# Cross-attention kernel: broadcast row maxima moved from SBUF to a score bank of PSUM, with the tail's PSUM banks reassigned

A Trainium2 kernel in raw Bass, reviewed for correctness before it was run.

## The reference

~~~python
import numpy as np
import jax
import jax.numpy as jnp
def _softmax(x, axis=-1):
    return jax.nn.softmax(x, axis=axis)
def _gelu(x):
    return jax.nn.gelu(x, approximate=True)
def _silu(x):
    return jax.nn.silu(x)
def _sigmoid(x):
    return jax.nn.sigmoid(x)
def _layernorm(x, axis=-1, eps=1e-05):
    m = jnp.mean(x, axis=axis, keepdims=True)
    v = jnp.var(x, axis=axis, keepdims=True)
    return (x - m) / jnp.sqrt(v + eps)
def _scatter_add(tgt, idx, src, axis=0):
    return tgt.at[idx].add(src)
def _segment_sum(src, seg, n):
    return jax.ops.segment_sum(src, seg, n)
kernel_name = 'mk_xattn_seq_d1_seqx_r4_bc1146'
def setup_inputs(seed: int=0):
    np.random.seed(seed)
    _w = jnp.asarray
    def _rec_inputs():
        import jax
        import jax.numpy as jnp
        _rk = jax.random.key(seed)
        x = -0.0003929 + 0.9999 * jax.random.normal(jax.random.fold_in(_rk, 1), (32, 112, 512), jnp.float32)
        _lenS = 112 - jax.random.randint(jax.random.fold_in(_rk, 7), (32,), 0, max(1, 112 // 4) + 1, jnp.int32)
        _lenS2 = 375 - jax.random.randint(jax.random.fold_in(_rk, 8), (32,), 0, max(1, 375 // 4) + 1, jnp.int32)
        _ctx_2048P = jax.random.normal(jax.random.fold_in(_rk, 11), (32, 16, 512), jnp.float32)
        _ctx_2048c = jax.random.dirichlet(jax.random.fold_in(_rk, 511), 0.3 * jnp.ones((16,), jnp.float32), (32, 375))
        _ctx_2048t = jnp.einsum('bsk,bkd->bsd', _ctx_2048c, _ctx_2048P)
        _ctx_2048t = _ctx_2048t * jax.lax.rsqrt(jnp.mean(jnp.square(_ctx_2048t)) + 1e-12) * 0.953939
        ctx_2048 = -8.57375e-05 + 0.999917 * (_ctx_2048t + 0.3 * jax.random.normal(jax.random.fold_in(_rk, 611), (32, 375, 512), jnp.float32))
        _validS = jnp.arange(112)[None, :] < _lenS[:, None]
        _validS2 = jnp.arange(375)[None, :] < _lenS2[:, None]
        _causal = jnp.tril(jnp.ones((112, 112), dtype=bool))
        mask_BxS2_bf1 = jnp.ones((32, 375), dtype=bool)
        return (x, ctx_2048, mask_BxS2_bf1)
    x, ctx_2048, mask_BxS2_bf1 = _rec_inputs()
    def _L0_xattn_setup():
        import jax, jax.numpy as jnp
        import numpy as np
        HIDDEN = 512
        HEADS = 16
        HEAD_DIM = HIDDEN // HEADS
        LN_EPS = 1e-05
        GATE_INIT = 0.5
        def _layer_norm(x, gamma, beta):
            mu = jnp.mean(x, axis=-1, keepdims=True)
            var = jnp.mean(jnp.square(x - mu), axis=-1, keepdims=True)
            return (x - mu) * jax.lax.rsqrt(var + LN_EPS) * gamma + beta
        key = jax.random.key(seed)
        ks = jax.random.split(key, 8)
        B, T_TEXT, T_AUDIO = (4, 512, 375)
        s = 0.02
        return {'hidden_states': jax.random.normal(ks[0], (B, T_TEXT, HIDDEN), jnp.float32), 'audio_kv': jax.random.normal(ks[1], (B, T_AUDIO, HIDDEN), jnp.float32), 'audio_attention_mask': jnp.ones((B, T_AUDIO), dtype=bool), 'Wq': jax.random.normal(ks[2], (HIDDEN, HIDDEN), jnp.float32) * s, 'Wk': jax.random.normal(ks[3], (HIDDEN, HIDDEN), jnp.float32) * s, 'Wv': jax.random.normal(ks[4], (HIDDEN, HIDDEN), jnp.float32) * s, 'Wo': jax.random.normal(ks[5], (HIDDEN, HIDDEN), jnp.float32) * s, 'ln_gamma': jnp.ones((HIDDEN,), jnp.float32), 'ln_beta': jnp.zeros((HIDDEN,), jnp.float32), 'gate': jnp.array([GATE_INIT], jnp.float32)}
    _L0_xattn_all = _L0_xattn_setup()
    _L0_xattn_in = {k: v for k, v in _L0_xattn_all.items() if k in ('Wq', 'Wk', 'Wv', 'Wo', 'ln_gamma', 'ln_beta', 'gate')}
    del _L0_xattn_all
    return {'x': x, 'ctx_2048': ctx_2048, 'mask_BxS2_bf1': mask_BxS2_bf1, 'L0_xattn_Wq': _L0_xattn_in['Wq'], 'L0_xattn_Wk': _L0_xattn_in['Wk'], 'L0_xattn_Wv': _L0_xattn_in['Wv'], 'L0_xattn_Wo': _L0_xattn_in['Wo'], 'L0_xattn_ln_gamma': _L0_xattn_in['ln_gamma'], 'L0_xattn_ln_beta': _L0_xattn_in['ln_beta'], 'L0_xattn_gate': _L0_xattn_in['gate']}
def reference(x, ctx_2048, mask_BxS2_bf1, L0_xattn_Wq, L0_xattn_Wk, L0_xattn_Wv, L0_xattn_Wo, L0_xattn_ln_gamma, L0_xattn_ln_beta, L0_xattn_gate):
    import jax
    import jax.numpy as jnp
    def _L0_xattn_ref(hidden_states, audio_kv, audio_attention_mask, Wq, Wk, Wv, Wo, ln_gamma, ln_beta, gate):
        import jax, jax.numpy as jnp
        import numpy as np
        HIDDEN = 512
        HEADS = 16
        HEAD_DIM = HIDDEN // HEADS
        LN_EPS = 1e-05
        GATE_INIT = 0.5
        def _layer_norm(x, gamma, beta):
            mu = jnp.mean(x, axis=-1, keepdims=True)
            var = jnp.mean(jnp.square(x - mu), axis=-1, keepdims=True)
            return (x - mu) * jax.lax.rsqrt(var + LN_EPS) * gamma + beta
        B, Tt, D = hidden_states.shape
        Ta = audio_kv.shape[1]
        scale = HEAD_DIM ** (-0.5)
        a = _layer_norm(audio_kv, ln_gamma, ln_beta)
        Q = (hidden_states @ Wq.T).reshape(B, Tt, HEADS, HEAD_DIM).transpose(0, 2, 1, 3)
        K = (a @ Wk.T).reshape(B, Ta, HEADS, HEAD_DIM).transpose(0, 2, 1, 3)
        V = (a @ Wv.T).reshape(B, Ta, HEADS, HEAD_DIM).transpose(0, 2, 1, 3)
        scores = jnp.einsum('bhtd,bhsd->bhts', Q, K) * scale
        mask = audio_attention_mask[:, None, None, :]
        scores = jnp.where(mask, scores, jnp.float32(-jnp.inf))
        attn = jax.nn.softmax(scores, axis=-1)
        out = jnp.einsum('bhts,bhsd->bhtd', attn, V)
        out = out.transpose(0, 2, 1, 3).reshape(B, Tt, D)
        out = out @ Wo.T
        return hidden_states + jnp.tanh(gate) * out
    x = _L0_xattn_ref(x, ctx_2048, mask_BxS2_bf1, L0_xattn_Wq, L0_xattn_Wk, L0_xattn_Wv, L0_xattn_Wo, L0_xattn_ln_gamma, L0_xattn_ln_beta, L0_xattn_gate)
    return x
_drawn_inputs = setup_inputs
def setup_inputs(seed=0):
    import zlib
    import numpy as np
    out = dict(_drawn_inputs(seed))
    spreads = {'L0_xattn_ln_gamma': (1.0, 0.6), 'L0_xattn_ln_beta': (0.0, 0.8)}
    factors = {'L0_xattn_Wq': 8.0, 'L0_xattn_Wk': 8.0}
    for name, (base, spread) in spreads.items():
        noise = np.random.default_rng([zlib.crc32(name.encode()), seed]).standard_normal(out[name].shape)
        drawn = base * np.exp(spread * noise) if base else spread * noise
        out[name] = jnp.asarray(drawn.astype(out[name].dtype))
    for name, factor in factors.items():
        out[name] = (out[name] * factor).astype(out[name].dtype)
    return out
~~~

## The kernel before

This version passed the check below.

Parts that the change does not touch are left out, as marked.

~~~python
from contextlib import ExitStack
import concourse.bass as bass
from concourse import mybir
F32 = mybir.dt.float32
F32R = mybir.dt.float32r
U8 = mybir.dt.uint8
ALU = mybir.AluOpType
ACT = mybir.ActivationFunctionType
AX = mybir.AxisListType
B, T, S, D = 32, 112, 375, 512
HEADS, HD = 16, 32
KT = D // 128
HC = 128 // HD
ST, SP_ = 3, 125
SE = S + 1
GB = 4
GROUPS = B // GB
GN = GB * T
SLOTS = B * KT
PAIRS = SLOTS // 2
HT = HC * T
BLK = HT // 32
NB = 6
VB = 3
XB = 4
QB = 3
SCALE = float(HD) ** -0.5
EPS = 1e-5
LOWEST = -3e38
WARM_UP = 7
PASSES = ((0, 0), (0, 1), (1, 0))
def xattn(nc, xT, x, ctx, ctxT, mask, wqT, wkT, wvT, woT, gamma, beta, gate, out, row_max):
    es = ExitStack()
    with es:
        def sb(name, shape, dt=F32):
            return es.enter_context(nc.sbuf_tensor(name, shape, dt))
        def sem(name):
            return es.enter_context(nc.semaphore(name))
        w_kvo = [sb(f"w_{w}", [128, 2, KT, D], F32R) for w in "kvo"]
        wk, wv, wo = w_kvo
        WN = KT * D
        QN = KT * T
        STAGED = 2 * GB * QN
        shared_q = sb("shared_q", [128, STAGED + QB * QN + 4 * WN])
        staged = shared_q[:, 0:STAGED].rearrange("p (g b c t) -> p g b c t", g=2, b=GB, c=KT)
        qT = shared_q[:, STAGED:STAGED + QB * QN].rearrange("p (b c t) -> p b c t", b=QB, c=KT)
        raw0 = STAGED + QB * QN
        raw_k, raw_v, raw_o, raw_q = [
            shared_q[:, raw0 + i * WN:raw0 + (i + 1) * WN].rearrange("p (c n) -> p c n", c=KT)
            for i in (1, 2, 3, 0)]
        prob = shared_q[:, raw0:raw0 + NB * ST * HT].rearrange("p (q j n) -> p q j n", q=NB, j=ST)
        q_kept = nc.dram_tensor("q_kept", (GROUPS, 128, GB * QN), F32, kind="Internal").ap()
        XR = 4 * KT * GN
        shared_r = sb("shared_r", [128, XR], F32R)
        behind_r = nc.sbuf_base
        def cut_r(at, *shape):
# ... lines 57 to 60 left out
            ap = shared_r[:, at:at + n].rearrange(
                f"p ({' '.join(names)}) -> p {' '.join(names)}", **dict(zip(names, shape)))
            return at + n, ap
        at, xr = cut_r(0, 2, 2, KT, GN)
        at, cT = cut_r(0, 2, 2, KT, SE)
        at, oT = cut_r(at, 2, KT, T)
        rest = behind_r - 4 * (XR - at)
        x4 = [nc.alloc_sbuf_tensor_at("x4", [128, HC * ST * BLK], F32, offset=rest),
              sb("x4_odd", [128, HC * ST * BLK])]
        rmax = nc.alloc_sbuf_tensor_at("rmax", [128, 2, ST * BLK], F32,
                                       offset=rest + 4 * HC * ST * BLK)
        sizes = {"v": VB * ST * D, "pv": 8 * T, "den": 4 * T, "kT": 2 * SE, "sum": 2 * HT,
                 "free": 560}
        place, at = {}, 0
        for name, n in sizes.items():
            place[name] = at
            at += n
        shared_f = sb("shared_f", [128, at])
        f_at = nc.sbuf_base - 4 * at
        wq = nc.alloc_sbuf_tensor_at("wq", [128, 2, KT, D], F32R, offset=f_at)
        XRAW = 2 * WN
        def cut_f(name):
            return shared_f[:, place[name]:place[name] + sizes[name]]
        xraw = shared_f[:, XRAW:XRAW + 2 * KT * GN].rearrange("p (g c n) -> p g c n", g=2, c=KT)
        MASK = XRAW + 2 * KT * GN
# ... lines 86 to 88 left out
        pv = cut_f("pv")
        den = cut_f("den")
        kT = cut_f("kT").rearrange("p (q s) -> p q s", q=2)
        psum = cut_f("sum").rearrange("p (q n) -> p q n", q=2)
        rows = sb("rows", [128, ST, D])
        cn = sb("cn", [128, 2 * KT, S])
        xy = sb("xy", [128, XB, D])
        gated = sb("gated", [128, D])
        gbo = sb("gbo", [128, D])
        mean_w = sb("mean_w", [128, 128])
        bv = sb("bv", [128, KT])
        ident = sb("ident", [128, 128])
        ones = sb("ones", [128, HD])
        maskT = sb("maskT", [128, ST, B])
        gam = sb("gam", [128, KT])
        bet = sb("bet", [128, KT])
        gat = sb("gat", [128, 1])
        stats = sb("stats", [128, ST, 6])
        mv = sb("mv", [128, 2, ST, 2])
        half = sb("half", [128, ST])
        vare = sb("vare", [128, ST])
        rs0 = sb("rs0", [128, ST])
        tmp = sb("tmp", [128, ST])
        rstd = sb("rstd", [128, 2, ST])
        top = sb("top", [128, BLK])
        dsum = sb("dsum", [128, BLK])
        rden = sb("rden", [128, BLK])
        spread = sb("spread", [128, HT])
        psum_all = es.enter_context(nc.psum_tensor("banks", [128, 8, 512], F32))
        bank = [psum_all[:, i, :] for i in range(8)]
        KB, VO = 6, 7
        last_bank = {2: (bank[2], bank[3]), 3: (bank[4], bank[5])}
        sum_k, sum_v, sum_b, part = gated, xy[:, 0, :], xy[:, 1, :], gbo
        mean_bank = {"k": bank[3], "v": bank[5]}
        bv_bank, bo_bank = bank[4][:, 0:KT], bank[5]
        ld_const = sem("ld_const")
        ld_w = {w: sem(f"ld_w{w}") for w in "kvo"}
        ld_wq = [sem(f"ld_wq{k}") for k in range(KT)]
        ld_x0 = [sem(f"ld_x0{k}") for k in range(KT)]
        ld_xT = [sem(f"ld_xT{i}") for i in range(2)]
        ld_rows = sem("ld_rows")
        ld_ctx = [sem(f"ld_ctx{i}") for i in range(2 * KT)]
        ld_x = [sem(f"ld_x{i}") for i in range(XB)]
        kept = [sem(f"kept{i}") for i in range(2)]
        ld_q = [sem(f"ld_q{i}") for i in range(QB)]
        ld_mask = sem("ld_mask")
        stored = [sem(f"stored{i}") for i in range(XB)]
        ident_done = sem("ident_done")
        ident_step = sem("ident_step")
        pad_done = sem("pad_done")
        wq_hi = sem("wq_hi")
        wq_done = sem("wq_done")
        x0_hi = sem("x0_hi")
        x0_done = sem("x0_done")
        xr_hi = sem("xr_hi")
        xr_done = sem("xr_done")
        w_hi = {w: sem(f"w_hi_{w}") for w in "kvo"}
        w_done = {w: sem(f"w_done_{w}") for w in "kvo"}
        mean_step = sem("mean_step")
# ... lines 148 to 183 left out
        spread_done = sem("spread_done")
        sub_done = sem("sub_done")
        exp_done = sem("exp_done")
        sum_half = sem("sum_half")
        sum_done = sem("sum_done")
        pv_mm = sem("pv_mm")
        pv_out = sem("pv_out")
        dsum_done = sem("dsum_done")
        rden_done = sem("rden_done")
        rspread_done = sem("rspread_done")
        o_norm = sem("o_norm")
        o_hi = sem("o_hi")
        o_done = sem("o_done")
# ... lines 197 to 209 left out
        wT = {"k": wkT, "v": wvT, "o": woT}
        def need(engine, s, value):
            if value > 0:
                engine.wait_ge(s, value)
        def q_bank(g, m):
            return bank[KT + (m + 2) % KT] if g else bank[m]
        def score_place(n, j):
            r = 3 * (n % 2) + j
            if r < 2:
                return (0, 1, 2, 3), (r, r, r, r)
            if r < 4:
                return (0, 1, 4, 5), (r, r, r - 2, r - 2)
            return (2, 3, 4, 5), (r - 2, r - 2, r - 2, r - 2)
        def score_view(n, j):
            banks, places = score_place(n, j)
            at = [512 * b + T * q for b, q in zip(banks, places)]
            whole = psum_all[0:SP_, 0, 0:T]
            return bass.AP(tensor=whole.tensor, offset=at[0],
                           ap=[whole.ap[0], [at[2] - at[0], 2], [512, 2], [1, T]])
        def whole(b):
            return 0 <= b < B - 1
        def pair(m):
            return 0 <= m < PAIRS
        def last_chunk(k):
            return pv[:, ((B - 1) % 2 * KT + k) * T:((B - 1) % 2 * KT + k + 1) * T]
        def load_ctx(queue, m):
            need(queue, c_done, m - 2 * KT + 1)
            queue.dma_start(cn[:, m % (2 * KT), :], ctxT_v[m // KT, :, m % KT, :]) \
                .then_inc(ld_ctx[m % (2 * KT)], 16)
        def load_rows(queue, c):
            need(queue, stats_done, c)
            for part in (slice(0, 120), slice(120, SP_)):
                queue.dma_start(rows[part, :, :], rows_v[c, part, :, :]).then_inc(ld_rows, 16)
        @block.sync
        def _(sync):
# ... lines 245 to 250 left out
            def load_x(c):
                need(sync, stored[c % XB], c // XB * 16)
                sync.dma_start(xy[0:T, c % XB, :], x[c, :, :]).then_inc(ld_x[c % XB], 16)
            def store(c):
# ... lines 255 to 342 left out
        def _(pool):
# ... lines 344 to 351 left out
            def mask_bias():
                pool.wait_ge(mask_out, 1)
                pool.tensor_scalar(maskT[0:SP_, :, :], maskT[0:SP_, :, :], -1.0, 3e38,
                                   ALU.add, ALU.mult).then_inc(mask_step, 1)
                pool.wait_ge(mask_step, 1)
                pool.tensor_scalar(maskT[0:SP_, :, :], maskT[0:SP_, :, :], 3e38, None, ALU.mult) \
                    .then_inc(mask_step, 1)
                pool.wait_ge(mask_step, 2)
            STEPS = 5
# ... lines 361 to 365 left out
            def row_statistics(c):
                P = SP_
# ... lines 368 to 379 left out
            def products(dst, raw, factor, s_step, s_ready):
                for k in range(KT):
# ... lines 382 to 386 left out
                    if k > 0:
                        pool.wait_ge(s_step, 2 * k)
                        pool.tensor_tensor(dst[:, :], dst[:, :], part[:, :], ALU.add) \
                            .then_inc(s_step if k < KT - 1 else s_ready, 1)
            def context_lo(m):
                p, k = m // KT % 2, m % KT
# ... lines 393 to 458 left out
            sum_chunks(SLOTS - KT)
            sum_chunks(SLOTS - KT + 1)
            result(B - 3)
            add_bias(B - 2)
# ... lines 463 to 465 left out
        def _(act):
# ... lines 467 to 493 left out
            def weight_hi(w, raw, dst):
                for k in range(KT):
                    if w == "o":
                        act.wait_ge(ld_w[w], 16)
                    else:
                        act.wait_ge(centred[w], k + 1)
                    act.activation(dst[:, 0, k, :], raw[:, k, :], ACT.Copy).then_inc(w_hi[w], 1)
# ... lines 501 to 520 left out
            def scores_out(n):
# ... lines 522 to 529 left out
                for j in range(ST):
                    act.activation(prob[0:SP_, n % NB, j, :]
                                   .rearrange("p (a h t) -> p a h t", a=2, h=2),
                                   score_view(n, j), ACT.Identity,
                                   bias=maskT[0:SP_, j, c:c + 1],
                                   scale=rstd[0:SP_, c % 2, j:j + 1]).then_inc(s_out, 1)
            def exponential(n):
                for j in range(ST):
                    act.wait_ge(sub_done, n * ST + j + 1)
                    act.activation(prob[0:SP_, n % NB, j, :], prob[0:SP_, n % NB, j, :],
                                   ACT.Exp, scale=SCALE).then_inc(exp_done, 1)
            def k_out(n):
                act.wait_ge(k_mm, n + 1)
                act.activation(kT[:, n % 2, :], bank[KB][:, 0:SE], ACT.Copy).then_inc(k_done, 1)
            def v_out(c, j, b=VO):
                act.wait_ge(v_mm, c * ST + j + 1)
                if j == 0:
                    act.wait_ge(rstd_done, c + 1)
                act.activation(v_sb[0:SP_, c % VB, j, :], bank[b][0:SP_, :], ACT.Copy,
                               scale=rstd[0:SP_, c % 2, j:j + 1]).then_inc(v_done, 1)
            def high_half(b):
                act.wait_ge(o_norm, b + 1)
                need(act, y_mm, b)
                act.activation(oT[:, 0, :, :].rearrange("p c t -> p (c t)"),
                               pv[:, b % 2 * HT:b % 2 * HT + HT], ACT.Copy).then_inc(o_hi, 1)
            def gated_out(b, at=VO):
                act.wait_ge(y_mm, b + 1)
                need(act, y_done, b)
                act.activation(gated[0:T, :], bank[at][0:T, :], ACT.Copy, scale=gat[0:T, 0:1]) \
                    .then_inc(y_out, 1)
            def last_high(k):
                act.wait_ge(last_norm, k + 1)
                act.activation(oT[:, 0, k, :], last_chunk(k), ACT.Copy).then_inc(last_hi, 1)
            def weighted_out(p, b=KB):
                act.wait_ge(pv_mm, p + 2)
                if p % KT == 0 and p > 0:
# ... lines 566 to 570 left out
                dst = shared_f[:, to_pv:to_pv + 2 * step] \
                    .rearrange("p (a n) -> p a n", a=2)[:, :, 0:2 * T]
                act.activation(dst, bank[b][:, 0:4 * T].rearrange("p (a n) -> p a n", a=2),
                               ACT.Copy).then_inc(pv_out, 2)
            def first_out(m):
                c, odd = divmod(m, 2)
                if not odd:
                    v_out(c, 0)
                elif c < B - 1:
                    v_out(c, 2)
                else:
                    gated_out(c - 3)
            def second_out(m):
# ... lines 584 to 588 left out
            def slot_pair(m):
# ... lines 590 to 594 left out
                if pair(m - 3):
                    weighted_out(2 * m - 6)
                if pair(m - 2):
                    exponential(2 * m - 3)
                if m == PAIRS - 1:
                    exponential(SLOTS - 4)
                if pair(m):
                    scores_out(2 * m)
                if m == PAIRS - 1:
                    exponential(SLOTS - 3)
                if pair(m):
                    scores_out(2 * m + 1)
                if pair(m + 1):
                    k_out(2 * m + 2)
                    first_out(m + 1)
                if m == -1:
                    act.wait_ge(mask_mm, 1)
                    act.activation(maskT[0:SP_, :, :],
                                   bank[3][0:SP_, 0:ST * B].rearrange("p (j b) -> p j b", j=ST),
                                   ACT.Copy).then_inc(mask_out, 1)
                for n in (2 * m + 6, 2 * m + 7):
                    if n < SLOTS:
                        context_hi(n)
                if pair(m + 1):
                    k_out(2 * m + 3)
                if pair(m - 1) and m < PAIRS - 1:
                    exponential(2 * m - 2)
            for m in range(-1, PAIRS):
                slot_pair(m)
            v_out(B - 1, 2)
            weighted_out(SLOTS - 6, 0)
            gated_out(B - 3, KB)
            high_half(B - 2)
            weighted_out(SLOTS - 4, 1)
            exponential(SLOTS - 2)
            gated_out(B - 2)
            exponential(SLOTS - 1)
            for k in range(KT):
                last_high(k)
        @block.vector
        def _(dve):
            def split(src, hi, lo, s_hi, count, s_done):
                dve.tensor_copy(hi, src).then_inc(s_hi, 1)
                dve.wait_ge(s_hi, count)
                dve.tensor_tensor(lo, src, hi.bitcast(F32), ALU.subtract).then_inc(s_done, 1)
            for k in range(KT):
                dve.wait_ge(ld_x0[k], 16)
                dve.tensor_copy(xr[:, 0, 0, k, :], xraw[:, 0, k, :]).then_inc(x0_hi, 1)
                dve.wait_ge(wq_hi, k + 1)
                dve.tensor_tensor(wq[:, 1, k, :], raw_q[:, k, :], wq[:, 0, k, :].bitcast(F32),
                                  ALU.subtract).then_inc(wq_done, 1)
                dve.wait_ge(x0_hi, k + 1)
                dve.tensor_tensor(xr[:, 0, 1, k, :], xraw[:, 0, k, :],
                                  xr[:, 0, 0, k, :].bitcast(F32), ALU.subtract) \
                    .then_inc(x0_done if k < KT - 1 else xr_done, 1)
            def x_group(n):
                i, g = divmod(n, 2)
                dve.wait_ge(ld_xT[g], (i + g) * 16)
                if n > 1:
                    dve.wait_ge(q_mm, (n - 1) * KT)
                split(xraw[:, g, :, :], xr[:, g, 0, :, :], xr[:, g, 1, :, :], xr_hi, n, xr_done)
            def statistics(c):
                dve.wait_ge(ld_rows, (c + 1) * 32)
                need(dve, rstd_done, c - 1)
                need(dve, stats_done, c)
                for j in range(ST):
                    dve.bn_stats(stats[0:SP_, j, :], rows[0:SP_, j, :]).then_inc(bn_step, 1)
                dve.wait_ge(bn_step, (c + 1) * ST)
                for j in range(ST):
                    last = dve.bn_aggr(mv[0:SP_, c % 2, j, :], stats[0:SP_, j, :])
                last.then_inc(stats_done, 1)
            def weight_lo(w, raw, dst):
                for k in range(KT):
                    dve.wait_ge(w_hi[w], k + 1)
                    dve.tensor_tensor(dst[:, 1, k, :], raw[:, k, :], dst[:, 0, k, :].bitcast(F32),
                                      ALU.subtract).then_inc(w_done[w], 1)
            def scaled_sum(w, raw, dst):
                dve.wait_ge(ld_w[w], 16)
                dve.tensor_scalar(dst[:, :], raw[:, 0, :], gam[:, 0:1], None, ALU.mult) \
                    .then_inc(sum_ready[w], 1)
                for k in range(1, KT):
                    dve.wait_ge(sum_ready[w], k)
                    dve.scalar_tensor_tensor(dst[:, :], raw[:, k, :], gam[:, k:k + 1], dst[:, :],
                                             ALU.mult, ALU.add).then_inc(sum_ready[w], 1)
            def centre(w, raw):
                dve.wait_ge(mean_mm[w], 1)
                if w == "v":
                    dve.wait_ge(b_ready, 1)
                for k in range(KT):
                    dve.scalar_tensor_tensor(raw[:, k, :], raw[:, k, :], gam[:, k:k + 1],
                                             mean_bank[w], ALU.mult, ALU.subtract) \
                        .then_inc(centred[w], 1)
            x_group(1)
            statistics(0)
            dve.wait_ge(ld_const, 48)
            scaled_sum("k", raw_k, sum_k)
            x_group(2)
            scaled_sum("v", raw_v, sum_v)
            centre("k", raw_k)
            x_group(3)
            weight_lo("k", raw_k, wk)
            centre("v", raw_v)
            x_group(4)
            weight_lo("v", raw_v, wv)
            x_group(5)
            weight_lo("o", raw_o, wo)
            statistics(1)
            x_group(6)
            x_group(7)
            dve.wait_ge(q_mm, (GROUPS - 1) * KT)
            for k in range(KT):
                dve.wait_ge(ld_ctx[k], 16)
                dve.tensor_copy(cT[:, 0, 0, k, 0:S], cn[:, k, :]).then_inc(c0_hi, 1)
                dve.wait_ge(c0_hi, k + 1)
                dve.tensor_tensor(cT[:, 0, 1, k, 0:S], cn[:, k, :],
                                  cT[:, 0, 0, k, 0:S].bitcast(F32), ALU.subtract).then_inc(c_done, 1)
            def row_maximum(p):
                dve.wait_ge(ld_max[p % 2], (p // 2 + 1) * 16)
                dve.tensor_reduce(top[:, :], x4[p % 2][:, :].rearrange("p (a k) -> p k a", k=BLK),
                                  AX.X, ALU.max).then_inc(top_done, 1)
                dve.wait_ge(top_done, p + 1)
                dve.transpose(spread[:, :].rearrange("p (k a) -> p k a", a=32),
                              top[:, :].unsqueeze(2).to_broadcast([128, BLK, 32])) \
                    .then_inc(spread_done, 1)
            def quadrant_maxima(n):
                need(dve, max_stored, 16 * (n - 1))
                for j in range(ST):
                    dve.wait_ge(s_out, n * ST + j + 1)
                    last = dve.tensor_reduce(
                        rmax[:, n % 2, BLK * j:BLK * j + BLK],
                        prob[:, n % NB, j, :].rearrange("p (k a) -> p k a", a=32),
                        AX.X, ALU.max, apply_transpose=True)
                last.then_inc(quad_max, 1)
            def subtract_maximum(p):
                dve.wait_ge(spread_done, p + 1)
                for j in range(ST):
                    dve.tensor_tensor(prob[0:SP_, p % NB, j, :], prob[0:SP_, p % NB, j, :],
                                      spread[0:SP_, :], ALU.subtract).then_inc(sub_done, 1)
            def normalise(b):
                dve.wait_ge(pv_out, b * KT + KT)
                dve.tensor_reduce(dsum[:, :], den.rearrange("p (k a) -> p k a", a=32), AX.X, ALU.max,
                                  apply_transpose=True).then_inc(dsum_done, 1)
                dve.wait_ge(dsum_done, b + 1)
                dve.reciprocal(rden[:, :], dsum[:, :]).then_inc(rden_done, 1)
                dve.wait_ge(rden_done, b + 1)
                dve.transpose(spread[:, :].rearrange("p (k a) -> p k a", a=32),
                              rden[:, :].unsqueeze(2).to_broadcast([128, BLK, 32])) \
                    .then_inc(rspread_done, 1)
                dve.wait_ge(rspread_done, b + 1)
                o = pv[:, b % 2 * HT:b % 2 * HT + HT]
                dve.tensor_tensor(o, o, spread[:, :], ALU.mult).then_inc(o_norm, 1)
            def low_half(b):
                dve.wait_ge(o_hi, b + 1)
                dve.tensor_tensor(oT[:, 1, :, :].rearrange("p c t -> p (c t)"),
                                  pv[:, b % 2 * HT:b % 2 * HT + HT],
                                  oT[:, 0, :, :].rearrange("p c t -> p (c t)").bitcast(F32),
                                  ALU.subtract).then_inc(o_done, 1)
            def last_divide(k):
                d = den[:, k * T:k * T + T]
                if k < 2:
                    dve.wait_ge(pv_out, SLOTS - 2)
                    dve.reciprocal(d, d).then_inc(last_step, 1)
                    o = last_chunk(k)
                else:
                    dve.wait_ge(pv_mm, SLOTS - KT + k + 1)
                    dve.reciprocal(d, last_bank[k][1][:, 0:T]).then_inc(last_step, 1)
                    o = last_bank[k][0][:, 0:T]
                dve.wait_ge(last_step, k + 1)
                dve.tensor_tensor(last_chunk(k), o, d, ALU.mult).then_inc(last_norm, 1)
            def last_low(k):
                dve.wait_ge(last_hi, k + 1)
                dve.tensor_tensor(oT[:, 1, k, :], last_chunk(k), oT[:, 0, k, :].bitcast(F32),
                                  ALU.subtract).then_inc(last_done, 1)
            def last_result():
                dve.wait_ge(xb_done, B)
                dve.wait_ge(y_mm, B)
                dve.wait_ge(y_done, B - 1)
                y = xy[0:T, (B - 1) % XB, :]
                dve.scalar_tensor_tensor(y, bank[KB][0:T, :], gat[0:T, 0:1], y, ALU.mult, ALU.add) \
                    .then_inc(y_done, 1)
            def without_maximum(p):
                row_maximum(p)
                subtract_maximum(p)
            def slot_pair(m):
# ... lines 779 to 785 left out
                if not odd and c > 1:
                    normalise(c - 2)
                if m == PAIRS - 1:
                    without_maximum(SLOTS - 4)
                    without_maximum(SLOTS - 3)
                quadrant_maxima(2 * m)
                quadrant_maxima(2 * m + 1)
                if pair(m - 1) and m < PAIRS - 1:
                    without_maximum(2 * m - 2)
                    without_maximum(2 * m - 1)
            for m in range(PAIRS):
                slot_pair(m)
            normalise(B - 2)
            low_half(B - 2)
            without_maximum(SLOTS - 2)
            without_maximum(SLOTS - 1)
            last_divide(0)
            last_divide(1)
# ... lines 804 to 811 left out
        def _(pe):
            def product(dst, pairs, start=True, stop=True):
                for k, (l, m) in enumerate(pairs):
                    last = pe.matmul(dst, l, m, start=(start and k == 0),
                                     stop=(stop and k == len(pairs) - 1))
                return last
            def q_group(n):
                pe.wait_ge(xr_done, n + 1)
# ... lines 820 to 834 left out
            def q_pass(g, k, m, a, c, e):
                return pe.matmul(q_bank(g, m)[:, 0:GN],
                                 wq[:, a, k, 128 * m:128 * m + 128], xr[:, g, c, k, :],
                                 start=(k == 0 and e == 0),
# ... lines 839 to 855 left out
            def first_q_group():
                for k in range(KT):
                    for e, (a, c) in enumerate(((0, 0), (1, 0), (0, 1))):
# ... lines 859 to 863 left out
                        elif k < KT - 1:
                            pe.wait_ge(x0_done, k + 1)
                        else:
                            pe.wait_ge(xr_done, 1)
                        for m in range(KT):
# ... lines 869 to 872 left out
            for _ in range(WARM_UP):
                pe.matmul(bank[7][:, 0:128], ident[:, :], ident[:, :], start=True, stop=True)
            first_q_group()
            q_group(1)
# ... lines 877 to 885 left out
            def project_k(n):
# ... lines 887 to 893 left out
                if n % 2:
                    pe.wait_ge(k_done, n)
                else:
                    need(pe, k_done, n)
                    need(pe, pv_out, n - 6)
                product(bank[KB][:, 0:SE],
                        [(wk[:, a, k, 128 * u:128 * u + 128], cT[:, c % 2, d, k, :])
                         for k in range(KT) for a, d in PASSES]).then_inc(k_mm, 1)
            def project_v(c, j, b=VO):
# ... lines 903 to 906 left out
                elif b == VO:
                    need(pe, v_done, c * ST + j)
                product(bank[b][0:SP_, :],
                        [(cT[:, c % 2, d, k, SP_ * j:SP_ * j + SP_], wv[:, a, k, :])
                         for k in range(KT) for a, d in PASSES]).then_inc(v_mm, 1)
            def output(b, behind_v, at=VO):
                pe.wait_ge(o_done, b + 1)
                pe.wait_ge(v_done, behind_v)
                product(bank[at][0:T, :],
                        [(oT[:, a, k, :], wo[:, d, k, :])
                         for k in range(KT) for a, d in PASSES]).then_inc(y_mm, 1)
            def last_output():
                pe.wait_ge(y_out, B - 2)
                for k in range(KT):
                    for e, (a, d) in enumerate(PASSES):
                        if e == 0:
                            pe.wait_ge(last_hi, k + 1)
                        if a == 1:
                            pe.wait_ge(last_done, k + 1)
                        last = pe.matmul(bank[KB][0:T, :], oT[:, a, k, :], wo[:, d, k, :],
                                         start=(k == 0 and e == 0),
                                         stop=(k == KT - 1 and e == len(PASSES) - 1))
                last.then_inc(y_mm, 1)
            def scores(n):
                c, u = divmod(n, KT)
                pe.wait_ge(k_done, n + 1)
                if u == 0:
                    pe.wait_ge(ld_q[c % QB], (c // QB + 1) * 16)
                if n % 2 == 0:
                    need(pe, s_out, n * ST)
                for j in range(ST):
                    banks, places = score_place(n, j)
                    if n % 2 and j == 1:
                        pe.wait_ge(s_row, n // 2 + 1)
                    for h in range(HC):
                        part = slice(HD * h, HD * h + HD)
                        last = pe.matmul(bank[banks[h]][0:SP_, T * places[h]:T * places[h] + T],
                                         kT[part, n % 2, SP_ * j:SP_ * j + SP_],
                                         qT[part, c % QB, u, :], start=True, stop=True)
                    if n % 2 == 0 and j == 1:
                        last.then_inc(s_row, 1)
                if n % 2:
                    last.then_inc(s_mm, 1)
            def weighted(p, j, dst):
                c, u = divmod(p, KT)
                for h in range(HC):
                    col = HD * (HC * u + h)
                    pe.matmul(dst[HD * h:HD * h + HD, :], v_sb[0:SP_, c % VB, j, col:col + HD],
                              prob[0:SP_, p % NB, j, T * h:T * h + T],
                              start=(j == 0), stop=(j == ST - 1))
            def denominator(term, dst, start, stop):
                for h in range(HC):
                    last = pe.matmul(dst[HD * h:HD * h + HD, :], ones[0:SP_, :],
                                     term[0:SP_, T * h:T * h + T], start=start, stop=stop)
                return last
            def weighted_sums(p, to):
                pe.wait_ge(v_done, (p // KT + 1) * ST)
                pe.wait_ge(exp_done, (p + 2) * ST)
# ... lines 965 to 971 left out
            def last_weighted_sums(p):
                to, to_den = last_bank[p % KT]
                for j in range(ST):
                    pe.wait_ge(exp_done, p * ST + j + 1)
# ... lines 976 to 978 left out
            def transpose_mask():
                pe.wait_ge(mask_f_done, 1)
                for j in range(ST):
                    last = pe.transpose(bank[3][0:SP_, B * j:B * j + B],
                                        mask_f[0:B, SP_ * j:SP_ * j + SP_], ident[0:B, 0:B])
                last.then_inc(mask_mm, 1)
            def slot_pair(m):
                c, odd = divmod(m, 2)
                project_k(2 * m)
                if not odd:
                    project_v(c, 0)
                elif c < B - 1:
                    project_v(c, 2)
                else:
                    output(c - 3, c * ST + 2)
                if m == 0:
                    transpose_mask()
                project_k(2 * m + 1)
                if not odd:
                    project_v(c, 1)
                if odd and 3 <= c < B - 1:
                    output(c - 3, c * ST + ST)
                if pair(m - 3):
                    pe.wait_ge(k_done, 2 * m + 2)
                    weighted_sums(2 * m - 6, bank[KB])
                if m == 0:
                    pe.wait_ge(mask_out, 1)
                scores(2 * m)
                scores(2 * m + 1)
            pe.wait_ge(q_out, (GROUPS - 1) * KT + 2)
            for m in range(PAIRS):
                slot_pair(m)
            pe.wait_ge(y_out, B - 3)
            project_v(B - 1, 2)
            pe.wait_ge(s_out, SLOTS * ST)
            weighted_sums(SLOTS - 6, bank[0])
            pe.wait_ge(pv_out, SLOTS - 6)
            output(B - 3, B * ST - 1, KB)
            weighted_sums(SLOTS - 4, bank[1])
            output(B - 2, B * ST)
            last_weighted_sums(SLOTS - 2)
            last_weighted_sums(SLOTS - 1)
            last_output()
def kernel(x, ctx_2048, mask_BxS2_bf1, L0_xattn_Wq, L0_xattn_Wk, L0_xattn_Wv, L0_xattn_Wo,
           L0_xattn_ln_gamma, L0_xattn_ln_beta, L0_xattn_gate):
    import numpy as np
    import concourse.bacc as bacc
    from concourse.bass_utils import run_bass_kernel_spmd
    x = np.ascontiguousarray(x)
    arrays = {
        "in_xT": np.ascontiguousarray(x.reshape(B * T, D).T),
        "in_x": x,
        "in_ctx": np.ascontiguousarray(ctx_2048),
        "in_ctxT": np.ascontiguousarray(np.asarray(ctx_2048).transpose(0, 2, 1)),
        "in_mask": np.ascontiguousarray(mask_BxS2_bf1).view(np.uint8),
        "in_wqT": np.ascontiguousarray(np.asarray(L0_xattn_Wq).T),
        "in_wkT": np.ascontiguousarray(np.asarray(L0_xattn_Wk).T),
        "in_wvT": np.ascontiguousarray(np.asarray(L0_xattn_Wv).T),
        "in_woT": np.ascontiguousarray(np.asarray(L0_xattn_Wo).T),
        "in_gamma": np.ascontiguousarray(np.asarray(L0_xattn_ln_gamma).reshape(KT, 128).T),
        "in_beta": np.ascontiguousarray(np.asarray(L0_xattn_ln_beta).reshape(KT, 128).T),
        "in_gate": np.ascontiguousarray(L0_xattn_gate),
    }
    nc = bacc.Bacc("TRN2", target_bir_lowering=False, num_devices=1)
    args = [nc.dram_tensor(n, a.shape, mybir.dt.from_np(a.dtype), kind="ExternalInput").ap()
            for n, a in arrays.items()]
    out = nc.dram_tensor("out", (B, T, D), F32, kind="ExternalOutput").ap()
    row_stats = nc.dram_tensor("row_stats", (B, 2 * S), F32, kind="Internal").ap()
    xattn(nc, *args, out, row_stats)
    return run_bass_kernel_spmd(nc, [arrays], core_ids=[0]).results[0]["out"]
~~~

## The change

The change places the broadcast row maxima in PSUM bank 0, so that the subtraction before the softmax exponential reads one operand from SBUF and one from PSUM instead of two from SBUF. That keeps the Vector engine off the SBUF read interface it shares with GpSimd. The score matmuls gain a wait on the subtractions, because they write the same bank. The reciprocal broadcast keeps an SBUF tile, `rspread`, which also serves the one pair of slots whose maxima are needed while bank 0 is busy, and the closing weighted sums move off bank 0.

~~~diff
--- before.py
+++ after.py
@@ -112,13 +112,14 @@
         rstd = sb("rstd", [128, 2, ST])
         top = sb("top", [128, BLK])
         dsum = sb("dsum", [128, BLK])
         rden = sb("rden", [128, BLK])
-        spread = sb("spread", [128, HT])
+        rspread = sb("rspread", [128, HT])
         psum_all = es.enter_context(nc.psum_tensor("banks", [128, 8, 512], F32))
         bank = [psum_all[:, i, :] for i in range(8)]
         KB, VO = 6, 7
-        last_bank = {2: (bank[2], bank[3]), 3: (bank[4], bank[5])}
+        spread = bank[0][:, 0:HT]
+        last_bank = {2: (bank[3], bank[4]), 3: (bank[5], bank[1])}
         sum_k, sum_v, sum_b, part = gated, xy[:, 0, :], xy[:, 1, :], gbo
         mean_bank = {"k": bank[3], "v": bank[5]}
         bv_bank, bo_bank = bank[4][:, 0:KT], bank[5]
         ld_const = sem("ld_const")
@@ -621,12 +622,12 @@
                     exponential(2 * m - 2)
             for m in range(-1, PAIRS):
                 slot_pair(m)
             v_out(B - 1, 2)
-            weighted_out(SLOTS - 6, 0)
+            weighted_out(SLOTS - 6, 1)
             gated_out(B - 3, KB)
             high_half(B - 2)
-            weighted_out(SLOTS - 4, 1)
+            weighted_out(SLOTS - 4, 2)
             exponential(SLOTS - 2)
             gated_out(B - 2)
             exponential(SLOTS - 1)
             for k in range(KT):
@@ -707,14 +708,16 @@
                 dve.tensor_copy(cT[:, 0, 0, k, 0:S], cn[:, k, :]).then_inc(c0_hi, 1)
                 dve.wait_ge(c0_hi, k + 1)
                 dve.tensor_tensor(cT[:, 0, 1, k, 0:S], cn[:, k, :],
                                   cT[:, 0, 0, k, 0:S].bitcast(F32), ALU.subtract).then_inc(c_done, 1)
+            def maxima_of(p):
+                return rspread[:, :] if p // 2 == PAIRS - 2 else spread
             def row_maximum(p):
                 dve.wait_ge(ld_max[p % 2], (p // 2 + 1) * 16)
                 dve.tensor_reduce(top[:, :], x4[p % 2][:, :].rearrange("p (a k) -> p k a", k=BLK),
                                   AX.X, ALU.max).then_inc(top_done, 1)
                 dve.wait_ge(top_done, p + 1)
-                dve.transpose(spread[:, :].rearrange("p (k a) -> p k a", a=32),
+                dve.transpose(maxima_of(p).rearrange("p (k a) -> p k a", a=32),
                               top[:, :].unsqueeze(2).to_broadcast([128, BLK, 32])) \
                     .then_inc(spread_done, 1)
             def quadrant_maxima(n):
                 need(dve, max_stored, 16 * (n - 1))
@@ -728,22 +731,22 @@
             def subtract_maximum(p):
                 dve.wait_ge(spread_done, p + 1)
                 for j in range(ST):
                     dve.tensor_tensor(prob[0:SP_, p % NB, j, :], prob[0:SP_, p % NB, j, :],
-                                      spread[0:SP_, :], ALU.subtract).then_inc(sub_done, 1)
+                                      maxima_of(p)[0:SP_, :], ALU.subtract).then_inc(sub_done, 1)
             def normalise(b):
                 dve.wait_ge(pv_out, b * KT + KT)
                 dve.tensor_reduce(dsum[:, :], den.rearrange("p (k a) -> p k a", a=32), AX.X, ALU.max,
                                   apply_transpose=True).then_inc(dsum_done, 1)
                 dve.wait_ge(dsum_done, b + 1)
                 dve.reciprocal(rden[:, :], dsum[:, :]).then_inc(rden_done, 1)
                 dve.wait_ge(rden_done, b + 1)
-                dve.transpose(spread[:, :].rearrange("p (k a) -> p k a", a=32),
+                dve.transpose(rspread[:, :].rearrange("p (k a) -> p k a", a=32),
                               rden[:, :].unsqueeze(2).to_broadcast([128, BLK, 32])) \
                     .then_inc(rspread_done, 1)
                 dve.wait_ge(rspread_done, b + 1)
                 o = pv[:, b % 2 * HT:b % 2 * HT + HT]
-                dve.tensor_tensor(o, o, spread[:, :], ALU.mult).then_inc(o_norm, 1)
+                dve.tensor_tensor(o, o, rspread[:, :], ALU.mult).then_inc(o_norm, 1)
             def low_half(b):
                 dve.wait_ge(o_hi, b + 1)
                 dve.tensor_tensor(oT[:, 1, :, :].rearrange("p c t -> p (c t)"),
                                   pv[:, b % 2 * HT:b % 2 * HT + HT],
@@ -933,8 +936,9 @@
                 if u == 0:
                     pe.wait_ge(ld_q[c % QB], (c // QB + 1) * 16)
                 if n % 2 == 0:
                     need(pe, s_out, n * ST)
+                    need(pe, sub_done, (n - 2) * ST)
                 for j in range(ST):
                     banks, places = score_place(n, j)
                     if n % 2 and j == 1:
                         pe.wait_ge(s_row, n // 2 + 1)
@@ -1010,14 +1014,15 @@
                 slot_pair(m)
             pe.wait_ge(y_out, B - 3)
             project_v(B - 1, 2)
             pe.wait_ge(s_out, SLOTS * ST)
-            weighted_sums(SLOTS - 6, bank[0])
+            weighted_sums(SLOTS - 6, bank[1])
             pe.wait_ge(pv_out, SLOTS - 6)
             output(B - 3, B * ST - 1, KB)
-            weighted_sums(SLOTS - 4, bank[1])
+            weighted_sums(SLOTS - 4, bank[2])
             output(B - 2, B * ST)
             last_weighted_sums(SLOTS - 2)
+            pe.wait_ge(pv_out, SLOTS - KT)
             last_weighted_sums(SLOTS - 1)
             last_output()
 def kernel(x, ctx_2048, mask_BxS2_bf1, L0_xattn_Wq, L0_xattn_Wk, L0_xattn_Wv, L0_xattn_Wo,
            L0_xattn_ln_gamma, L0_xattn_ln_beta, L0_xattn_gate):
~~~

## The check

The check is the build for the chip, then a run in the instruction-level simulator with its race detector on. The run must end, and the outputs must be finite and agree with the reference within bounds. The ways it can end:

A. it passes
B. a data race: two accesses to the same memory (SBUF, PSUM or DRAM) that nothing orders, a PSUM bank conflict among them
C. a semaphore race: a wait that different increments can meet, or an increment or clear that is not ordered with a wait and can change what the wait sees
D. deadlock or hang: instructions wait on each other for ever, whether the build finds the cycle, the simulator stops, or the run times out
E. NaN or inf turns up in an output or on the way
F. wrong values: finite, but they differ from the reference by more than the check allows
G. a read of memory that was never written or still holds another tile's data, or an access out of bounds
H. the build refuses the kernel: no space, an operand or instruction that the hardware rules do not allow, or a check of the builder such as low-precision accumulation
I. the chip stops the program with an error

## The review, before the run

Constants: `HT` = 448, `ST` = 3, `SLOTS` = 128, `PAIRS` = 64.

**Bank 0 in the steady loop.** The Tensor engine writes its columns 0:448 for even n (j = 0, 1, 2) and odd n (j = 0). The Scalar engine reads them in `scores_out`. The Vector engine now writes and reads them as `spread`.
- In pair m the Vector engine runs `without_maximum(2 * m - 2)` and `(2 * m - 1)` after `quadrant_maxima(2 * m + 1)`. That function waits `s_out` up to 3(2m+2), so every score of the pair has been written and read out.
- The next writer is `scores(2m+2)`. `need(pe, sub_done, (n - 2) * ST)` asks for 6m, which is all three subtractions of slots 0 to 2m-1.
- `scores(2m+3)` follows in Tensor program order.
- The Scalar engine next reads bank 0 only after those matmuls. No two engines meet in the bank.

**Ends of the loop.**
- n = 0 and n = 2 wait for nothing, and pair 0 makes no subtraction. n = 4 waits for 6, which pair 1 supplies.
- `scores(126)` waits for 372, which is slots 0 to 123, finished in pair 62.
- Slots 124 and 125 are subtracted in pair 63 before `quadrant_maxima(126)`, while bank 0 may be receiving scores. For them p // 2 = 62 = `PAIRS - 2`, so `maxima_of` gives `rspread`.
- Slots 126 and 127 use bank 0 after the last `s_out`, and the Tensor engine never writes that bank again.

**`rspread`.** Only the Vector engine touches it. Each read after a write waits on `spread_done` or `rspread_done`. Overwriting after a read is ordered by the `top_done` or `rden_done` wait ahead of each transpose, as for the old tile.

**Tail banks.**
- The Tensor engine first waits `s_out` ≥ 384. Then 122/123 use bank 1, 124/125 use bank 2, 126 uses banks 3 and 4, and 127 uses banks 5 and 1.
- The Scalar calls match: `weighted_out(SLOTS - 6, 1)` and `weighted_out(SLOTS - 4, 2)`.
- Only bank 1 is reused. `pe.wait_ge(pv_out, SLOTS - KT)` asks for 124. Each `weighted_out` adds 2, and the calls for 0, 2, …, 122 make 62 × 2 = 124, so the read of bank 1 is finished.
- `last_divide(2)` reads banks 4 and 3 while the Tensor engine writes 5 and 1. `last_divide(3)` waits `pv_mm` 128.
- Numerator and denominator of each last slot stay in different banks, so their interleaved accumulation groups do not clear each other's bits.

**Deadlock.** The new edge makes `scores(2m+2)` wait for subtraction 2m-1.
- The Scalar engine already ran `exponential(2m-1)`, which needs that subtraction, before `scores_out(2m+2)`. No path through later Scalar work can close a cycle.
- A cycle would need the maxima load for slot 2m-1 to sit behind a wait met only by `scores(2m+2)` or later Tensor work. A q load waiting on `s_mm` in the unseen DMA queue code is one candidate. It would have to be issued more than one pair early, which is improbable.
- The tail's new wait is already implied: slot 126 can be exponentiated only after `normalise(B - 2)`, which itself waits `pv_out` 124.

**Semaphores.** `sub_done` has one producer, the Vector engine, and `pv_out` has one, the Scalar engine. Both rise monotonically, so no different increment can meet a wait.

**Legality.** The Trainium skill's PSUM page lets VectorE write 4-byte elements there and take at most one tensor input from PSUM. The transpose output is fp32 and 1792 bytes, inside one bank. The subtraction has one PSUM input and one SBUF input. `spread` is an access pattern that accepts both `rearrange` and slicing.

**Initialisation and values.** The transpose fills all 128 partitions and 448 columns before each read. The next score matmuls use `start=True`, so Vector data in the bank is overwritten. The arithmetic is the same fp32 as before. SBUF layout is unchanged, since `rspread` replaces a tile of equal size.

Least trusted place: the new `sub_done` wait set against the unseen DMA queue order, then the builder's acceptance of a Vector transpose into PSUM.

A 87%, B 3%, C 1%, D 4%, E 0.5%, F 1%, G 1%, H 2%, I 0.5%.

Forecast: A

## The result

The version passed the check.

## An earlier try

An earlier version of this change failed with a data race:

~~~text
PsumBankConflict: PSUM bank conflict (core 0): DVE WRITE(banks) and the earlier PE WRITE(banks) both use PSUM bank 0, partitions 0-31, and nothing orders them: the earlier instruction is PE instruction #6902 and engine DVE is only synchronized with PE instructions through #6857. Two engines may not access one 2048-byte PSUM bank within the same 32-partition quadrant at the same time, reads included and whether or not their bytes overlap (here partitions 0-124 on PE and 0-127 on DVE): the bank is one single-ported RAM per partition and the hardware does not arbitrate. On trn2 the NEFF runs to completion and NRT reports TRAINIUM_NC_ERROR_TYPE_PSUM_COLLISION (NRT_EXEC_COMPLETED_WITH_ERR, code 1004), a colliding read can return corrupted data and a colliding Activation or DVE write is mostly dropped; measured for every pairing of a PE write, an Activation read or write and a DVE read or write in one block, clean across quadrants and across banks. Order the two with a semaphore wait, or put them on different banks. (neuron-cc's scheduler fences such pairs, in a pass concourse does not run; Tile serializes the accesses to each PSUM bank.)
[cut]
~~~

From that version to this one:

~~~diff
--- before.py
+++ after.py
@@ -703,40 +703,42 @@
             x_group(6)
             x_group(7)
             dve.wait_ge(q_mm, (GROUPS - 1) * KT)
             for k in range(KT):
                 dve.wait_ge(ld_ctx[k], 16)
                 dve.tensor_copy(cT[:, 0, 0, k, 0:S], cn[:, k, :]).then_inc(c0_hi, 1)
                 dve.wait_ge(c0_hi, k + 1)
                 dve.tensor_tensor(cT[:, 0, 1, k, 0:S], cn[:, k, :],
                                   cT[:, 0, 0, k, 0:S].bitcast(F32), ALU.subtract).then_inc(c_done, 1)
+            def maxima_of(p):
+                return rspread[:, :] if p // 2 == PAIRS - 2 else spread
             def row_maximum(p):
                 dve.wait_ge(ld_max[p % 2], (p // 2 + 1) * 16)
                 dve.tensor_reduce(top[:, :], x4[p % 2][:, :].rearrange("p (a k) -> p k a", k=BLK),
                                   AX.X, ALU.max).then_inc(top_done, 1)
                 dve.wait_ge(top_done, p + 1)
-                dve.transpose(spread.rearrange("p (k a) -> p k a", a=32),
+                dve.transpose(maxima_of(p).rearrange("p (k a) -> p k a", a=32),
                               top[:, :].unsqueeze(2).to_broadcast([128, BLK, 32])) \
                     .then_inc(spread_done, 1)
             def quadrant_maxima(n):
                 need(dve, max_stored, 16 * (n - 1))
                 for j in range(ST):
                     dve.wait_ge(s_out, n * ST + j + 1)
                     last = dve.tensor_reduce(
                         rmax[:, n % 2, BLK * j:BLK * j + BLK],
                         prob[:, n % NB, j, :].rearrange("p (k a) -> p k a", a=32),
                         AX.X, ALU.max, apply_transpose=True)
                 last.then_inc(quad_max, 1)
             def subtract_maximum(p):
                 dve.wait_ge(spread_done, p + 1)
                 for j in range(ST):
                     dve.tensor_tensor(prob[0:SP_, p % NB, j, :], prob[0:SP_, p % NB, j, :],
-                                      spread[0:SP_, :], ALU.subtract).then_inc(sub_done, 1)
+                                      maxima_of(p)[0:SP_, :], ALU.subtract).then_inc(sub_done, 1)
             def normalise(b):
                 dve.wait_ge(pv_out, b * KT + KT)
                 dve.tensor_reduce(dsum[:, :], den.rearrange("p (k a) -> p k a", a=32), AX.X, ALU.max,
                                   apply_transpose=True).then_inc(dsum_done, 1)
                 dve.wait_ge(dsum_done, b + 1)
                 dve.reciprocal(rden[:, :], dsum[:, :]).then_inc(rden_done, 1)
                 dve.wait_ge(rden_done, b + 1)
                 dve.transpose(rspread[:, :].rearrange("p (k a) -> p k a", a=32),
                               rden[:, :].unsqueeze(2).to_broadcast([128, BLK, 32])) \
~~~

## Which parts matter

Each of these was run through the same check:

- the change without its part at lines 732 to 732 (from `spread[0:SP_, :], ALU.subtract).then_inc(sub_done, 1)`) of the kernel before: failed with a data race ("PsumBankConflict: PSUM bank conflict (core 0): DVE READ(banks) and the earlier PE WRITE(banks) both use PSUM bank 0, partitions 0-31, and nothing orders them: the earlier instruction is PE instruction #6902 and engine DVE is only synchronized with PE instructions through #6857. Two engines may not access one 2048-byte PSUM bank within the same 32-partition quadrant at the same time, reads included and whether or not their bytes overlap (here partitions 0-124 on PE and 0-124 on DVE): the bank is one single-ported RAM per partition and the hardware does no")
- the change without its part at lines 740 to 745 (from `dve.transpose(spread[:, :].rearrange("p (k a) -> p k a", a=32),`) of the kernel before: failed with a data race ("PsumBankConflict: PSUM bank conflict (core 0): DVE WRITE(banks) and the earlier Activation READ(banks) both use PSUM bank 0, partitions 0-31, and nothing orders them: the earlier instruction is Activation instruction #133 and engine DVE is only synchronized with Activation instructions through #126. Two engines may not access one 2048-byte PSUM bank within the same 32-partition quadrant at the same time, reads included and whether or not their bytes overlap (here partitions 0-124 on Activation and 0-127 on DVE): the bank is one single-ported RAM per part")
- the change without its part at lines 937 to 1020 (from `for j in range(ST):`) of the kernel before: failed with a data race ("PsumBankConflict: PSUM bank conflict (core 0): PE WRITE(banks) and the earlier DVE READ(banks) both use PSUM bank 0, partitions 0-31, and nothing orders them: the earlier instruction is DVE instruction #97 and engine PE is only synchronized with DVE instructions through #74. Two engines may not access one 2048-byte PSUM bank within the same 32-partition quadrant at the same time, reads included and whether or not their bytes overlap (here partitions 0-124 on DVE and 0-124 on PE): the bank is one single-ported RAM per partition and the hardware does not a")

## Why

`spread` now lies in PSUM bank 0, which the score matmuls also write and the Scalar engine reads out. PSUM must be ordered by bank and quadrant, so every Vector access to `spread` has to fall between the last readout of bank 0 in one pair and the first score matmul into it in the next, or after the last pair's readout.

**Vector after scores.** In pair m from 1 to 62, `without_maximum(2 * m - 2)` and `without_maximum(2 * m - 1)` come after `quadrant_maxima(2 * m + 1)`. That function waits `dve.wait_ge(s_out, n * ST + j + 1)`, up to 3(2m+2), so the pair's scores have been read out.

**Scores after Vector.** `need(pe, sub_done, (n - 2) * ST)` makes `scores(2m+2)` wait for 6m, which is every subtraction through slot 2m-1.
- In the printed code the older waits reach only slot 2m-3. The Scalar engine runs `exponential(2m-3)` before `scores_out(2m+1)`, and `weighted_sums(2m-4)` asks for exponentials through slot 2m-3.
- The run without lines 937 to 1020 failed with a PE write after a DVE read of bank 0, both on partitions 0-124. In the printed code those are the rows of the score matmuls and of `maxima_of(p)[0:SP_, :]`.
- That part also held tail edits. The rows reported point to the missing `sub_done` wait, not to the tail.

**Pair 63.** Here the Vector order changes: `without_maximum(SLOTS - 4)` and `without_maximum(SLOTS - 3)` come before `quadrant_maxima(126)`. Nothing has told the Vector engine that the pair's scores are done, so bank 0 is not free.
- `maxima_of` sends slots 124 and 125 (p // 2 = 62) to `rspread`.
- The earlier try lacked only this function and its two uses. It failed with a DVE write after a PE write of bank 0.
- With the destination switched but the subtraction still reading `spread`, the check failed with a DVE read against PE instruction #6902, the same instruction as in the earlier try. Both uses are needed.
- Slots 126 and 127 may return to bank 0. `quadrant_maxima(127)` has waited `s_out` to 384, and the Tensor engine's tail uses banks 1 to 5 and the `KB` and `VO` banks.

**The reciprocal broadcast.** `normalise(c - 2)` also runs before the pair's `quadrant_maxima`, so it cannot use bank 0. The run that left it on `spread` failed with a DVE write against a Scalar read. In SBUF, `rspread` belongs to the Vector engine alone. Its two uses do not overlap: pair 63 is odd and has no `normalise`, and `normalise(B - 2)` follows the loop.

**Tail banks.** Weighted sums for 122/123 use bank 1, those for 124/125 use bank 2, slot 126 uses banks 3 and 4, and slot 127 uses banks 5 and 1. Among these sums, bank 1 is the only one used twice. `pe.wait_ge(pv_out, SLOTS - KT)` asks for 124, the value reached when `weighted_out(SLOTS - 6, 1)` is done.

**No hang.** The Scalar engine already needs subtraction 2m-1 for `exponential(2m-1)` before `scores_out(2m+2)`. The new wait therefore only brings forward a dependence that pair m+1 already had. The passing run shows that no unprinted queue wait closes a cycle.

**Not settled.** No run leaves out the `sub_done` wait alone, the tail renumbering alone or the final `pv_out` wait alone. That last wait looks implied, because slot 126's exponential follows `normalise(B - 2)`, which itself waits `pv_out` 124. Removing it was not run. No timing is shown, so the intended relief of the shared SBUF read interface is unmeasured.

## On a chip

The pass shows ordered bank accesses and right values in the simulator, but no run on a chip is shown. The Trainium skill's page "VectorE: DVE Perf Modes" lists the Vector transpose as going to SBUF, while its PSUM page allows 4-byte Vector writes, so a Vector transpose into PSUM on silicon, and any gain in speed, rests on nothing shown.

## The review in hindsight

The forecast was right. The deciding step was the one on the last pair: "Slots 124 and 125 are subtracted in pair 63 before `quadrant_maxima(126)`, while bank 0 may be receiving scores." The earlier try failed there, and `maxima_of` is what separates it from this version.

The review also gave the right value for the new wait, 6m at `scores(2m+2)`. It did not compute how far the older waits reached, which is slot 2m-3 in the printed code, so it argued that the wait suffices but not that it is necessary. The run without that part, which also dropped the tail edits, points to the need for it.

Its worry over the unseen DMA queue order was reasonable and was settled only by the run. Its remark that the tail's new wait is already implied agrees with the printed code but was not run.

## What to carry to other kernels

When a scratch tile moves from SBUF into a PSUM bank that other engines use, list every access to it and find a wait that orders each one with the bank's other users, in both directions and for the whole bank. Check separately the trips where the code order differs, such as the last pair and any helper called earlier in the trip: here those places raced when left on bank 0, while the steady loop was ordered by its waits. If an access cannot be ordered, give it other storage and change its writer and its reader together, since changing only the writer still failed here.
